# A change to a kernel

A Trainium2 kernel in Tile for eight cores. Each change is traced through the code before it is run; then its result is given, and at the end why.

## The inputs

From the reference program:

~~~python
kernel_name = 'mk_xattn_ffn_d1_seqx_r4_92d52c'
~~~

The reference program's inputs, by name, type and shape, before any split over the cores:

~~~text
x: bfloat16 [16, 256, 512]
ctx_2048: bfloat16 [16, 256, 512]
L0_ffn_W1: bfloat16 [2048, 512]
L0_ffn_W2: bfloat16 [512, 2048]
~~~

## The kernel

This version passes the check below.

~~~python
import numpy as np
from contextlib import ExitStack
import concourse.bass as bass
from concourse import mybir
from concourse.replica_groups import PhysicalAddress, get_dma_mask_from_physical, logical_to_physical_core_id
from concourse.masks import make_identity
F32 = mybir.dt.float32
BF16 = mybir.dt.bfloat16
I16 = mybir.dt.int16
I32 = mybir.dt.int32
ALU = mybir.AluOpType
ACT = mybir.ActivationFunctionType
AX = mybir.AxisListType
P = 128
GROUPS = [list(range(8))]
ALL = ("core_a", "core_b", "hbm")
PSUM = bass.MemoryType.PSUM
def input_shard_spec():
    return {
        "x": (ALL, None, None),
        "ctx_2048": (ALL, None, None),
        "L0_ffn_W1": (ALL, None),
        "L0_ffn_W2": (None, ALL),
    }
REDO = 'res x1 bs hi_ lo_ av ve2 r2 ma mb mx qs xi dq xq fl xc'.split()
LIMIT = 60.0
SEND = (mybir.EngineType.Pool,)
ORDER = """
x0 c0 x1 x2 c1 w2 x3 w1 c2 c3 st0 ag0 ve0 wp11 wab1 rs0 vp0 wc11 ap0 wab2 wp21 sqk0 s000 vc0 s001 st1 e000 ag1
st3 pw vp1 sqk1 s002 e001 vc1 ag3 st2 vp3 s003 e002 ag2 ve wc21 vc3 vp2 e003 s010 rs vc2 ap1 wp10 e010 s011
ap2 pv00 wc10 own sendp sqq2 e011 parts ap3 s012 sqk3 nr00 wp20 e012 s013 sqq3 tot sqk2 mw sqq1 nmk0 s100 e013
th hi10 nmk1 sqq0 e100 s101 hi11 pv01 lo10 tn10 e101 sendw10 lo21 s102 all10 hi21 nr01 nmk2 s103 e102 res0
wc20 tn21 e103 nmk3 lo11 lo_0 s110 bs0 nmq0 e110 s111 nmq1 hi_0 e111 s112 av0 ve20 ma0 mb0 mx0 peakk r20 nmq2
e112 s113 qs0 dq0 nmq3 tn11 sendw11 pv10 hi20 e113 peakq all11 s200 x10 bad flagp s201 nr10 e200 flag xi0 pv11
e201 xq0 fl0 nr11 s202 branch e202 xc0 res1 z00 lo20 lo_1 bs1 th00 hi_1 s203 e203 z01 av1 g00 ve21 x11 ma1 r21
s210 ab00 e210 pv20 mb1 mx1 qs1 xi1 dq1 z02 th01 xq1 fl1 g01 th02 xc1 z03 ab01 g02 th03 s211 z10 ab02 e211 g03
z13 ab03 th10 m10 g10 th13 s212 e212 nr20 s213 z11 g13 e213 ab10 gp0 s300 hm0 tn20 z12 sf0 th11 sb0 g11 pv21
sendw20 sendw21 all20 e300 ab11 th12 nr21 sp0 s301 s302 gi00 e301 gi01 res2 gc00 g12 s303 gc01 e302 ab12 all21
s310 gi03 e303 ab13 dn000 lo_2 gc03 e310 s311 s312 bs2 hi_2 e311 dn001 x12 av2 ve22 gi02 s313 e312 m11 pv30
gc02 mb2 rsb0 r22 ma2 mx2 e313 qs2 gp1 dn002 dq2 xi2 nr30 hm1 sf1 pv31 sb1 xq2 fl2 rsb1 nr31 dn003 xc2 res3
hd1 hd0 z20 y00 bs3 ys00 lo_3 yr00 av3 ve23 mb3 r23 sp1 hi_3 gi10 z21 x13 gc10 g20 ma3 mx3 dq3 gi11 gc11 qs3
xi3 out00 g21 dn100 xq3 ab20 fl3 xc3 dn101 ab21 z30 m12 z33 gi12 gc12 gi13 gc13 gp2 g30 dn102 hm2 g33 sf2 sb2
sp2 ab30 dn103 gi20 gc20 z31 gi22 y10 ys10 gc22 z32 g31 yr10 gi21 gc21 rsb2 hd2 ab31 g32 dn200 gi23 gc23 dn201
ab32 ab33 m13 out10 dn202 gp3 hm3 dn203 sf3 sb3 sp3 y20 ys20 gi30 gc30 yr20 dn300 gi33 gc33 rsb3 gi31 gc31 hd3
gi32 dn301 gc32 dn302 dn303 dn310 out20 dn311 y30 dn312 ys30 dn313 y31 yr30 ys31 yr31 out30 out31
""".split()
class Plan:
    INIT = {"ACT": 2.95, "Pool": 2.1}
    def __init__(self, slots):
        self.ops, self.slots, self.done = {}, slots, []
    def pending(self, name):
        return any(name in o["frees"] and n not in self.done for n, o in self.ops.items())
    def add(self, name, eng, dur, deps, fn, alloc=None, frees=(), bias=0.0):
        assert name not in self.ops, name
        self.ops[name] = dict(
            name=name, eng=eng, dur=dur, deps=list(deps), fn=fn, alloc=alloc, frees=list(frees), bias=bias
        )
    def run(self):
        assert sorted(ORDER) == sorted(self.ops)
        for n in ORDER:
            assert all(d in self.done for d in self.ops[n]["deps"]), n
            self.done.append(n)
            self.ops[n]["fn"]()
class Kernel:
    def __init__(self, tc, ins, outs, es):
        self.tc, self.nc = tc, tc.nc
        self.x, self.ctx, self.w1, self.w2 = ins["x"], ins["ctx_2048"], ins["L0_ffn_W1"], ins["L0_ffn_W2"]
        self.out = outs[0]
        pool = lambda name, bufs, **kw: es.enter_context(tc.tile_pool(name=name, bufs=bufs, **kw))
        self.const = pool("const", 1)
        self.work = pool("work", 2)
        self.small = pool("small", 4)
        self.ps = {tag: pool("ps_" + tag, 2, space=PSUM) for tag in "saf"}
        self.v = {}
    def c(self, name, shape, dt):
        t = self.const.tile(shape, dt, name=name)
        self.v[name] = t
        return t
    def w(self, name, shape, dt, tag):
        if self.redo and self.plan.pending(name):
            return self.v[name]
        t = self.work.tile(shape, dt, tag=tag, name=name)
        self.v[name] = t
        return t
    def s(self, name, n=1, dt=F32):
        if self.redo:
            return self.v[name]
        t = self.const.tile([P, n], dt, name=name)
        self.v[name] = t
        return t
    def p(self, name, shape, dt, tag):
        if self.redo and self.plan.pending(name):
            return self.v[name]
        tag = "f" if self.redo else tag
        t = self.ps[tag].tile(shape, dt, tag=tag, name=name)
        self.v[name] = t
        return t
    def send(self, dst, src, key, pattern="R p f -> S p R f"):
        recv = self.cc.sems[self.sent]
        self.sent += 1
        inc = self.cc.remote_dma_broadcast_einops(dst, src, remote_sem=recv, repeat=pattern)
        self.cc.wait_inc(recv, inc, acquire=[dst])
    def gather(self, every, mine, rows):
        nc, recv = self.nc, self.cc.sems[self.sent]
        self.sent += 1
        for arm in self.tc.SwitchCoreId([mybir.EngineType.Pool, mybir.EngineType.SP]):
            rank = arm.logical % 8
            phys = [logical_to_physical_core_id(arm.logical - rank + r, arm.node_id_4) for r in range(8)]
            masks = [get_dma_mask_from_physical(p, phys[0]) for p in phys]
            if rank:
                to = PhysicalAddress.from_phys(phys[0])
                self.cc.remote_dma(
                    every[:, rank],
                    mine,
                    remote_sem=recv,
                    pid=to.pnc,
                    routing_id=to.rid,
                    dma_engine_mask=masks[rank],
                )
            else:
                self.cc.wait_inc(recv, sum(m.bit_count() for m in masks[1:]), acquire=[every])
                nc.sync.dma_start(out=rows[:, 0], in_=mine)
                nc.sync.dma_start(out=rows[:, 1:8], in_=every[:, 1:8])
    def load(self):
        nc, c = self.nc, self.c
        xr = self.x[:, :, :].rearrange("b (u p) m -> p (b u) m", p=P)
        cr = self.ctx[:, :, :].rearrange("b (u p) m -> p (b u) m", p=P)
        self.xall = c("xall", [P, 4, 512], BF16)
        self.xs = [self.xall[:, t] for t in range(4)]
        self.call = c("call", [P, 4, 512], BF16)
        self.cs = [self.call[:, t] for t in range(4)]
        w1t, w2t = c("w1t", [P, 2, 512], BF16), c("w2t", [P, 4, 256], BF16)
        nc.sync.dma_start(out=self.xs[0], in_=xr[:, 0])
        nc.scalar.dma_start(out=w1t[:], in_=self.w1[:, :].rearrange("(j p) d -> p j d", p=P))
        nc.sync.dma_start(out=self.cs[0], in_=cr[:, 0])
        nc.scalar.dma_start(out=w2t[:], in_=self.w2[:, :].rearrange("(k p) f -> p k f", p=P))
        for t in range(1, 4):
            nc.sync.dma_start(out=self.xs[t], in_=xr[:, t])
        for t in range(1, 4):
            nc.sync.dma_start(out=self.cs[t], in_=cr[:, t])
        self.yall = [c(f"yall{t}", [P, 8, 512], BF16) for t in range(4)]
        half = self.half = c("half", [P, 4], F32)
        nc.gpsimd.memset(half[:], -0.5)
        warm = c("warm", [P, 2], F32)
        nc.scalar.activation(warm[:, 0:1], half[:, 0:1], ACT.Exp)
        idf = c("idf", [P, P], F32)
        make_identity(nc, idf[:])
        self.idb = c("idb", [P, P], BF16)
        nc.vector.tensor_copy(self.idb[:], idf[:])
        self.ones = c("ones", [P, P], F32)
        nc.vector.memset(self.ones[:], 1.0)
        self.blk = c("blk", [P, 28], BF16)
        nc.gpsimd.memset(self.blk[:], 0.0)
        for j in range(4):
            nc.gpsimd.memset(self.blk[32 * j : 32 * j + 32, 12 + j : 13 + j], 1.0)
        self.mv = c("mv", [P, 4, 2], F32)
        self.ve = c("ve", [P, 4], F32)
        self.rs = c("rs", [P, 4], F32)
        self.qall = c("qall", [P, 4, 512], BF16)
        self.qn = [self.qall[:, t] for t in range(4)]
        self.vt = [c(f"vt{t}", [P, 4, 4, 33], BF16) for t in range(4)]
        self.at = [c(f"at{t}", [P, 4, P], BF16) for t in range(4)]
        self.x1 = [c(f"xx{t}", [P, 512], F32) for t in range(4)]
        self.xqt = [c(f"xqt{t}", [P, 4, P], BF16) for t in range(4)]
        self.g = 2 * [c(f"g{t}", [P, 16, P], BF16) for t in range(2)]
        self.gf = 2 * [c(f"gf{t}", [P, 16, P], BF16) for t in range(2)]
        for t in range(4):
            nc.gpsimd.memset(self.vt[t][:, :, :, 32:33], 1.0)
        self.parts = c("parts", [P, 8, 2], F32)
        self.all1 = c("all1", [P, 8, 1024], BF16)
        self.all2 = c("all2", [P, 8, 1024], BF16)
    def plan_norm1(self, t):
        nc, add = self.nc, self.plan.add
        def st():
            nc.vector.bn_stats(self.s(f"st{t}", 6)[:], self.xs[t])
        def ag():
            nc.vector.bn_aggr(self.mv[:, t, :], self.v[f"st{t}"][:])
        def ve():
            nc.gpsimd.tensor_scalar(self.ve[:, t : t + 1], self.mv[:, t, 1:2], 1e-5, None, ALU.add)
        def rs():
            nc.gpsimd.tensor_tensor(self.rs[:, t : t + 1], self.ve[:, t : t + 1], self.half[:, 0:1], ALU.pow)
        def ves():
            nc.gpsimd.tensor_scalar(self.ve[:, 1:4], self.mv[:, 1:4, 1], 1e-5, None, ALU.add)
        def rss():
            nc.gpsimd.tensor_tensor(self.rs[:, 1:4], self.ve[:, 1:4], self.half[:, 0:3], ALU.pow)
        def ap():
            nc.vector.tensor_scalar(
                self.qn[t], self.xs[t], self.mv[:, t, 0:1], self.rs[:, t : t + 1], ALU.subtract, ALU.mult
            )
        def vp():
            vp = self.p(f"vp{t}", [P, 512], BF16, "a")
            for c in range(4):
                nc.tensor.transpose(vp[:, c * P : (c + 1) * P], self.cs[t][:, c * P : (c + 1) * P], self.idb[:])
            self.have.add(f"vp{t}")
        def vc():
            nc.vector.tensor_copy(
                self.vt[t][:, :, :, 0:32], self.v[f"vp{t}"][:].rearrange("p (c h v) -> p c h v", c=4, h=4)
            )
            self.have.add(f"vt{t}")
        add(f"st{t}", "DVE", 0.6, [f"x{t}"] + (["ap0"] if t else []), st)
        add(f"ag{t}", "DVE", 0.08, [f"st{t}"], ag)
        if t == 0:
            add("ve0", "Pool", 0.18, ["ag0"], ve)
            add("rs0", "Pool", 0.51, ["ve0"], rs)
        if t == 3:
            add("ve", "Pool", 0.18, ["ag1", "ag2", "ag3"], ves)
            add("rs", "Pool", 0.52, ["ve"], rss)
        add(f"ap{t}", "DVE", 0.33, ["rs" if t else "rs0"], ap)
        add(f"vp{t}", "PE", 0.43, [f"c{t}"], vp, alloc="a")
        add(f"vc{t}", "DVE", 0.34, [f"vp{t}"], vc, frees=[f"vp{t}"])
        def sq(e, which, src):
            def go():
                sq = self.g["qk".index(which)][:, 4 * t : 4 * t + 4].rearrange("p a b -> p (a b)")
                self.v[f"sq{which}{t}"] = sq
                e.tensor_tensor(sq, src, src, ALU.mult)
            return go
        def nm(which):
            def go():
                if t == 0:
                    self.p("norm" + which, [16, 512], F32, "f")
                nc.tensor.matmul(
                    self.v["norm" + which][:],
                    self.blk[:, 12 - 4 * t : 28 - 4 * t],
                    self.v[f"sq{which}{t}"],
                    start=t == 0,
                    stop=t == 3,
                )
            return go
        add(f"sqq{t}", "DVE", 0.34, [f"ap{t}"], sq(nc.vector, "q", self.qn[t]))
        add(f"sqk{t}", "Pool", 1.11, [f"c{t}", "sendp" if t > 1 else "rs0"], sq(nc.gpsimd, "k", self.cs[t]))
        for w in "qk":
            deps = [f"sq{w}{t}"] + ([f"nm{w}{t-1}"] if t else [f"sq{w}3"])
            add(f"nm{w}{t}", "PE", 0.43, deps, nm(w), alloc=None if t else "f")
    def plan_guard(self):
        nc, add = self.nc, self.plan.add
        def mx(i, which):
            def go():
                if "peaks" not in self.v:
                    self.c("peaks", [16, 2], F32)
                nc.vector.tensor_reduce(self.v["peaks"][:, i : i + 1], self.v["norm" + which][:], AX.X, ALU.max)
            return go
        def bad():
            prod = self.c("prod", [16, 1], F32)
            m = self.v["peaks"]
            nc.vector.tensor_tensor(prod[:], m[:, 0:1], m[:, 1:2], ALU.mult)
            self.c("bad", [16, 1], F32)
            nc.vector.tensor_scalar(self.v["bad"][:], prod[:], LIMIT * abs(LIMIT) * 32.0, None, ALU.is_gt)
        def fl():
            f = self.p("flagp", [1, 1], F32, "f")
            nc.tensor.matmul(f[:], self.v["bad"][:], self.ones[0:16, 0:1], start=True, stop=True)
        def fc():
            nc.vector.tensor_copy(self.c("flag", [1, 1], I32)[:], self.v["flagp"][:])
        def br():
            flag = self.nc.values_load(self.v["flag"][0:1, 0:1])
            with self.tc.If(flag > 0, preferred_fallthrough_block=False, name="guard"):
                self.safe_attention()
        for i, w in enumerate("qk"):
            add("peak" + w, "DVE", 0.6, [f"nm{w}3"], mx(i, w), frees=[f"nm{w}0"])
        add("bad", "DVE", 0.3, ["peakq", "peakk"], bad)
        add("flagp", "PE", 0.1, ["bad"], fl, alloc="f")
        add("flag", "DVE", 0.07, ["flagp"], fc, frees=["flagp"])
        add("branch", ("PE", "ACT", "DVE", "Pool"), 0.3, ["flag", "wc11", "wc21", "own"], br, bias=0.0)
    def safe_attention(self):
        nc, v = self.nc, self.v
        scale = float(1.0 / np.sqrt(32.0))
        def tile_body(t):
            one = bass.ds(t, 1)
            qn, ct = self.w("fqn", [P, 512], BF16, "hi"), self.w("fct", [P, 512], BF16, "lo")
            nc.vector.tensor_copy(qn[:].unsqueeze(1), self.qall[:, one, :])
            nc.vector.tensor_copy(ct[:].unsqueeze(1), self.call[:, one, :])
            vs = self.w("fvs", [P, 4, 4, 33], BF16, "fvs")
            vp = self.p("fvp", [P, 512], BF16, "f")
            for c in range(4):
                cols = slice(c * P, c * P + P)
                nc.tensor.transpose(vp[:, cols], ct[:, cols], self.idb[:])
            nc.vector.memset(vs[:, :, :, 32:33], 1.0)
            nc.vector.tensor_copy(vs[:, :, :, 0:32], vp[:].rearrange("p (c h v) -> p c h v", c=4, h=4))
            at = self.w("fat", [P, 4, P], BF16, "fat")
            with self.tc.For_i(0, 4) as mc:
                qm = self.w("fqm", [P, P], BF16, "m1")
                nc.vector.tensor_copy(qm[:], qn[:, bass.ds(mc * P, P)])
                am = self.w("fam", [P, P], BF16, "m2")
                for j in range(4):
                    rows = slice(32 * j, 32 * j + 32)
                    s = self.p(f"fs{j}", [P, 512], F32, "f")
                    nc.tensor.matmul(s[:], qm[rows, :], ct[rows, :], start=True, stop=True)
                    mx = self.small.tile([P, 1], F32, tag="fmx", name=f"fmx{j}")
                    nc.vector.tensor_reduce(mx[:], s[:], AX.X, ALU.max)
                    nc.vector.tensor_scalar(mx[:], mx[:], -scale, None, ALU.mult)
                    e = self.w(f"fe{j}", [P, 512], BF16, "fe")
                    nc.scalar.activation(e[:], s[:], ACT.Exp, bias=mx[:], scale=scale)
                    ep = self.p(f"fp{j}", [P, 512], BF16, "f")
                    for c in range(4):
                        nc.tensor.transpose(ep[:, c * P : (c + 1) * P], e[:, c * P : (c + 1) * P], self.idb[:])
                    et = self.w(f"ft{j}", [P, 512], BF16, "ft")
                    nc.vector.tensor_copy(et[:], ep[:])
                    o = self.p(f"fo{j}", [P, 33], F32, "f")
                    for c in range(4):
                        nc.tensor.matmul(o[:], et[:, c * P : (c + 1) * P], vs[:, c, j, :], start=c == 0, stop=c == 3)
                    rd = self.small.tile([P, 1], F32, tag="frd", name=f"frd{j}")
                    nc.vector.reciprocal(rd[:], o[:, 32:33])
                    nc.vector.tensor_scalar(am[:, rows], o[:, 0:32], rd[:], None, ALU.mult)
                nc.vector.tensor_copy(at[:, bass.ds(mc, 1), :], am[:].unsqueeze(1))
            xp = self.p("fx", [P, 512], BF16, "f")
            for mc in range(4):
                nc.tensor.transpose(xp[:, mc * P : (mc + 1) * P], at[:, mc, :], self.idb[:])
            nc.vector.tensor_tensor(self.xall[:, one, :], self.xall[:, one, :], xp[:].unsqueeze(1), ALU.add)
        with self.tc.For_i(0, 4) as t:
            tile_body(t)
        have = self.have
        for t in range(4):
            nc.vector.memset(self.cs[t], 0.0)
            if f"vt{t}" in have:
                nc.vector.memset(self.vt[t][:, :, :, 0:32], 0.0)
            elif f"vp{t}" in have:
                nc.vector.memset(v[f"vp{t}"][:], 0.0)
            for pr in range(2):
                if f"at{t}{pr}" in have:
                    nc.vector.memset(self.at[t][:, :, pr * 64 : pr * 64 + 64], 0.0)
                elif f"pv{t}{pr}" in have:
                    nc.vector.memset(v[f"pv{t}{pr}"][:], 0.0)
                    nc.vector.memset(v[f"pv{t}{pr}"][:, :, :, 32:33], 1.0)
                else:
                    for c in range(4):
                        if f"e{t}{pr}{c}" in have:
                            nc.vector.memset(v[f"pexp{t}{pr}"][:, c], 1.0)
                        elif f"s{t}{pr}{c}" in have:
                            nc.vector.memset(v[f"s{t}{pr}{c}"][:], 0.0)
        self.redo = True
        for name in list(self.plan.done):
            if name[:-1] in REDO:
                self.plan.ops[name]["fn"]()
        self.redo = False
    def plan_weights(self):
        nc, add, v = self.nc, self.plan.add, self.v
        flat = lambda w: v[f"w{w}t"][:].rearrange("p a b -> p (a b)")
        def ab(w):
            def go():
                if w == 1:
                    self.c("part", [P, 2], F32)
                nc.scalar.activation(
                    self.w(f"junk{w}", [P, 1024], BF16, "ab8")[:], flat(w), ACT.Abs, accum_out=v["part"][:, w - 1 : w]
                )
            return go
        def pw():
            nc.tensor.matmul(self.p("pw", [P, 2], F32, "f")[:], self.ones[:], v["part"][:], start=True, stop=True)
        def own():
            nc.vector.tensor_copy(self.c("own", [P, 2], F32)[:], v["pw"][:])
        def sendp():
            self.send(self.parts[:], v["own"][:], "parts")
        def tot():
            nc.vector.tensor_reduce(self.s("tot", 2)[:], self.parts[:].rearrange("p r f -> p f r"), AX.X, ALU.add)
        def mw():
            self.mw = self.s("mw", 2)
            nc.vector.tensor_scalar(self.mw[:], v["tot"][:], 1.0 / (2048 * 512), 1e-5, ALU.mult, ALU.max)
        def th():
            nc.vector.tensor_scalar(self.s("th", 2)[:], self.mw[:], 0.5, None, ALU.mult)
            nc.vector.tensor_scalar(self.s("nth", 2)[:], self.mw[:], -0.5, None, ALU.mult)
        def tp(w, h):
            def go():
                pt = self.p(f"wp{w}{h}", [P, 512], BF16, "f")
                src = flat(w)
                for k in range(4):
                    o = h * 512 + k * P if w == 1 else k * 256 + h * P
                    nc.tensor.transpose(pt[:, k * P : (k + 1) * P], src[:, o : o + P], self.idb[:])
            return go
        def cp(w, h):
            def go():
                nc.vector.tensor_copy(self.c(f"wc{w}{h}", [P, 512], BF16)[:], v[f"wp{w}{h}"][:])
            return go
        def hi(w, h):
            def go():
                t = self.w(f"hi{w}{h}", [P, 512], BF16, "hi")
                nc.vector.tensor_scalar(t[:], v[f"wc{w}{h}"][:], v["th"][:, w - 1 : w], None, ALU.is_gt)
            return go
        def lo(w, h):
            def go():
                t = self.w(f"lo{w}{h}", [P, 512], BF16, "lo")
                nc.vector.tensor_scalar(t[:], v[f"wc{w}{h}"][:], v["nth"][:, w - 1 : w], None, ALU.is_lt)
            return go
        def tn(w, h):
            def go():
                t = self.c(f"mine{w}{h}", [P, 512], BF16)
                nc.vector.tensor_tensor(t[:], v[f"hi{w}{h}"][:], v[f"lo{w}{h}"][:], ALU.subtract)
            return go
        def sw(w, h):
            def go():
                every = (self.all1, self.all2)[w - 1]
                self.send(every[:, :, h * 512 : h * 512 + 512], v[f"mine{w}{h}"][:], f"all{w}{h}")
            return go
        add("wab1", "ACT", 1.04, ["w1"], ab(1))
        add("wab2", "ACT", 1.04, ["w2", "wab1"], ab(2))
        add("pw", "PE", 0.1, ["wab1", "wab2"], pw, alloc="f")
        add("own", "DVE", 0.07, ["pw"], own, frees=["pw"])
        add("sendp", "Pool", 0.1, ["own"], sendp)
        add("parts", "DMA", 0.6, ["sendp"], lambda: None)
        add("tot", "DVE", 0.09, ["parts"], tot)
        add("mw", "DVE", 0.07, ["tot"], mw)
        add("th", "DVE", 0.14, ["mw"], th)
        last = "sendp"
        for w in (1, 2):
            for h in range(2):
                n = f"{w}{h}"
                add("wp" + n, "PE", 0.43, [f"w{w}"], tp(w, h), alloc="f")
                add("wc" + n, "DVE", 0.33, ["wp" + n], cp(w, h), frees=["wp" + n])
                add("hi" + n, "DVE", 0.26, ["wc" + n, "th"], hi(w, h), alloc="hi")
                add("lo" + n, "DVE", 0.26, ["wc" + n, "th"], lo(w, h), alloc="lo")
                add("tn" + n, "DVE", 0.33, ["hi" + n, "lo" + n], tn(w, h), frees=["hi" + n, "lo" + n])
                add("sendw" + n, "Pool", 0.1, ["tn" + n, last], sw(w, h), bias=40.0 if w == 1 else 0.0)
                add("all" + n, "DMA", 3.2, ["sendw" + n], lambda: None)
                last = "sendw" + n
    def plan_attention(self, t):
        nc, add, v = self.nc, self.plan.add, self.v
        def sc(pr, c):
            def go():
                s = self.p(f"s{t}{pr}{c}", [P, 2, 512], F32, "s")
                for i in range(2):
                    rows = slice(32 * (pr * 2 + i), 32 * (pr * 2 + i) + 32)
                    nc.tensor.matmul(
                        s[:, i, :],
                        self.cs[t][rows, c * P : (c + 1) * P],
                        self.qn[t][rows, :],
                        start=True,
                        stop=True,
                    )
                self.have.add(f"s{t}{pr}{c}")
            return go
        def ex(pr, c):
            def go():
                if c == 0:
                    self.w(f"pexp{t}{pr}", [P, 4, 2, 512], BF16, "pexp")
                nc.scalar.activation(
                    v[f"pexp{t}{pr}"][:, c], v[f"s{t}{pr}{c}"][:], ACT.Exp, scale=float(1.0 / np.sqrt(32.0))
                )
                self.have.add(f"e{t}{pr}{c}")
            return go
        def pv(pr):
            def go():
                pv = self.p(f"pv{t}{pr}", [P, 2, 4, 33], F32, "a")
                pexp = v[f"pexp{t}{pr}"]
                for i in range(2):
                    for mc in range(4):
                        for c in range(4):
                            nc.tensor.matmul(
                                pv[:, i, mc, :],
                                pexp[:, c, i, mc * P : (mc + 1) * P],
                                self.vt[t][:, c, pr * 2 + i, :],
                                start=c == 0,
                                stop=c == 3,
                            )
                self.have.add(f"pv{t}{pr}")
            return go
        def nr(pr):
            def go():
                pv = v[f"pv{t}{pr}"]
                rd = self.small.tile([P, 2, 4, 1], F32, tag="rd", name=f"rd{t}{pr}")
                nc.vector.reciprocal(rd[:], pv[:, :, :, 32:33])
                nc.vector.tensor_tensor(
                    self.at[t][:].rearrange("p m (i c) -> p i m c", c=32)[:, pr * 2 : pr * 2 + 2],
                    pv[:, :, :, 0:32],
                    rd[:].to_broadcast([P, 2, 4, 32]),
                    ALU.mult,
                )
                self.have.add(f"at{t}{pr}")
            return go
        for pr in range(2):
            for c in range(4):
                n = f"{t}{pr}{c}"
                add("s" + n, "PE", 0.35, [f"ap{t}", f"c{t}"] + self.last_s, sc(pr, c), alloc="s")
                add("e" + n, "ACT", 0.91, ["s" + n] + self.last_e, ex(pr, c), alloc=None if c else "pexp", frees=["s" + n])
                self.last_s, self.last_e = ["s" + n], ["e" + n]
            add(f"pv{t}{pr}", "PE", 0.95, [f"e{t}{pr}3", f"vc{t}"], pv(pr), alloc="a", frees=[f"e{t}{pr}0"])
            add(f"nr{t}{pr}", "DVE", 0.6, [f"pv{t}{pr}"], nr(pr), frees=[f"pv{t}{pr}"])
    def plan_quant1(self, t):
        nc, add, v = self.nc, self.plan.add, self.v
        def res():
            x1p, at = self.p(f"res{t}", [P, 512], F32, "a"), self.at[t]
            nc.tensor.matmul(x1p[:], self.idb[:], self.xs[t], start=True, stop=False, skip_group_check=True)
            for mc in range(4):
                nc.tensor.matmul(
                    x1p[:, mc * P : (mc + 1) * P], at[:, mc, :], self.idb[:], start=False, stop=mc == 3, skip_group_check=True
                )
        def x1():
            nc.scalar.copy(self.x1[t][:], v[f"res{t}"][:])
        def st():
            nc.vector.bn_stats(self.s(f"bs{t}", 6)[:], v[f"res{t}"][:])
        def hi():
            nc.vector.tensor_reduce(self.s(f"hi_{t}")[:], v[f"res{t}"][:], AX.X, ALU.max)
        def lo():
            nc.vector.tensor_reduce(self.s(f"lo_{t}")[:], v[f"res{t}"][:], AX.X, ALU.min)
        def ag():
            nc.vector.bn_aggr(self.s(f"mv2{t}", 2)[:], v[f"bs{t}"][:])
        def ve():
            nc.gpsimd.tensor_scalar(self.s(f"ve2{t}")[:], v[f"mv2{t}"][:, 1:2], 1e-5, None, ALU.add)
        def r2():
            nc.gpsimd.tensor_tensor(self.s(f"r2{t}")[:], v[f"ve2{t}"][:], self.half[:, 0:1], ALU.pow)
        def ma():
            nc.vector.tensor_scalar(
                self.s(f"ma{t}")[:], v[f"hi_{t}"][:], v[f"mv2{t}"][:, 0:1], 1.0 / 127.0, ALU.subtract, ALU.mult
            )
        def mb():
            nc.vector.tensor_scalar(
                self.s(f"mb{t}")[:], v[f"lo_{t}"][:], v[f"mv2{t}"][:, 0:1], -1.0 / 127.0, ALU.subtract, ALU.mult
            )
        def mx():
            floor = float(1e-5 * np.sqrt(1e-5) / 127.0)
            nc.vector.tensor_scalar(self.s(f"mx{t}")[:], v[f"ma{t}"][:], v[f"mb{t}"][:], floor, ALU.max, ALU.max)
        def qs():
            nc.vector.reciprocal(self.s(f"qs{t}")[:], v[f"mx{t}"][:])
        def xi():
            nc.vector.tensor_scalar(
                self.w(f"xi{t}", [P, 512], I16, "xi")[:], self.x1[t][:], v[f"mv2{t}"][:, 0:1], v[f"qs{t}"][:], ALU.subtract, ALU.mult
            )
        def dq():
            nc.gpsimd.tensor_scalar(
                self.s(f"dq{t}")[:], v[f"mx{t}"][:], v[f"r2{t}"][:], self.mw[:, 0:1], ALU.mult, ALU.mult
            )
        def xq():
            nc.vector.tensor_scalar(self.w(f"xq{t}", [P, 512], BF16, "xq")[:], v[f"xi{t}"][:], v[f"dq{t}"][:], None, ALU.mult)
        def fl():
            pt = self.p(f"fl{t}", [P, 512], BF16, "a")
            for k in range(4):
                nc.tensor.transpose(pt[:, k * P : (k + 1) * P], v[f"xq{t}"][:, k * P : (k + 1) * P], self.idb[:])
        def xc():
            nc.vector.tensor_copy(self.xqt[t][:], v[f"fl{t}"][:].rearrange("p (k n) -> p k n", k=4))
        add(f"res{t}", "PE", 0.55, [f"nr{t}0", f"nr{t}1"], res, alloc="a")
        add(f"x1{t}", "ACT", 0.48, [f"lo_{t}", f"hi_{t}", f"bs{t}"], x1, frees=[f"res{t}"])
        add(f"bs{t}", "DVE", 0.6, [f"res{t}"], st, frees=[f"res{t}"])
        add(f"hi_{t}", "DVE", 0.6, [f"res{t}"], hi, frees=[f"res{t}"])
        add(f"lo_{t}", "DVE", 0.6, [f"res{t}"], lo, frees=[f"res{t}"])
        add(f"av{t}", "DVE", 0.08, [f"bs{t}"], ag)
        add(f"ve2{t}", "Pool", 0.18, [f"av{t}"], ve)
        add(f"r2{t}", "Pool", 0.51, [f"ve2{t}"], r2)
        add(f"ma{t}", "DVE", 0.13, [f"hi_{t}", f"av{t}"], ma)
        add(f"mb{t}", "DVE", 0.13, [f"lo_{t}", f"av{t}"], mb)
        add(f"mx{t}", "DVE", 0.13, [f"ma{t}", f"mb{t}"], mx)
        add(f"qs{t}", "DVE", 0.08, [f"mx{t}"], qs)
        add(f"xi{t}", "DVE", 0.46, [f"qs{t}", f"x1{t}"], xi, alloc="xi")
        add(f"dq{t}", "Pool", 0.32, [f"mx{t}", f"r2{t}", "mw"], dq)
        add(f"xq{t}", "DVE", 0.27, [f"xi{t}", f"dq{t}"], xq, alloc="xq", frees=[f"xi{t}"])
        add(f"fl{t}", "PE", 0.3, [f"xq{t}"], fl, alloc="a", frees=[f"xq{t}"])
        add(f"xc{t}", "DVE", 0.34, [f"fl{t}"], xc, frees=[f"fl{t}"], bias=(30.0, 20.0, 10.0, 0.0)[t])
    def plan_ffn(self, t):
        nc, add, v = self.nc, self.plan.add, self.v
        late = t >= 2
        n = 8 if t == 2 else 4
        parts = 16 // n
        g, gf = self.g[t], self.gf[t]
        gain = 1.0 if late else 0.5
        place = ("DVE", "ACT", "DVE", "ACT") if late else ("DVE", "Pool", "Pool", "Pool")
        def up(q):
            def go():
                z = self.p(f"z{t}{q}", [P, n, P], F32, "s" if late else "f")
                for i in range(n):
                    f = q * n + i
                    r, j = f % 8, f // 8
                    for k in range(4):
                        o = j * 512 + k * P
                        nc.tensor.matmul(z[:, i, :], self.all1[:, r, o : o + P], self.xqt[t][:, k, :], start=k == 0, stop=k == 3)
            return go
        def tanh(q):
            def go():
                nc.scalar.activation(self.w(f"th{t}{q}", [P, n, P], F32, "tanh")[:], v[f"z{t}{q}"][:], ACT.Tanh, scale=0.5)
            return go
        def gg(q):
            def go():
                nc.vector.scalar_tensor_tensor(
                    g[:, q * n : q * n + n], v[f"th{t}{q}"][:], 1.0, v[f"z{t}{q}"][:], ALU.add, ALU.mult
                )
            return go
        def silu(q):
            def go():
                nc.scalar.activation(g[:, q * n : q * n + n], v[f"z{t}{q}"][:], ACT.Silu)
            return go
        def ab(q):
            def go():
                rn = self.w(f"rn{t}{q}", [P, 4, P], BF16, f"rn{t % 2}")
                a = self.w(f"ab{t}{q}", [P, n, P], BF16, f"ab{n}") if n == 8 or q else rn
                nc.vector.tensor_scalar(a[:].bitcast(I16), g[:, q * n : q * n + n].bitcast(I16), 0x7FFF, None, ALU.bitwise_and)
                if n == 8:
                    b = self.w(f"af{t}{q}", [P, 4, P], BF16, "af") if q else rn
                    nc.vector.tensor_tensor(b[:], a[:, 0:4], a[:, 4:8], ALU.max)
                    a = b
                if q:
                    nc.vector.tensor_tensor(rn[:], v[f"run{t}"][:], a[:], ALU.max)
                v[f"run{t}"] = rn
            return go
        def m1():
            run = v[f"run{t}"]
            m2 = self.w(f"m2{t}", [P, 2, P], BF16, "m2")
            nc.vector.tensor_tensor(m2[:], run[:, 0:2], run[:, 2:4], ALU.max)
            nc.vector.scalar_tensor_tensor(
                self.w(f"m1{t}", [P, P], BF16, "m1")[:], m2[:, 0], 1e-5 / gain, m2[:, 1], ALU.max, ALU.max
            )
        def gp():
            nc.tensor.transpose(self.p(f"gp{t}", [P, P], BF16, "a")[:], v[f"m1{t}"][:], self.idb[:])
        def hm():
            nc.vector.tensor_reduce(self.s(f"hm{t}")[:], v[f"gp{t}"][:], AX.X, ALU.max)
        def sf():
            nc.vector.reciprocal(self.s(f"sf{t}")[:], v[f"hm{t}"][:])
        def sb():
            nc.vector.tensor_scalar(self.s(f"sb{t}", 1, BF16)[:], v[f"sf{t}"][:], 127.0, None, ALU.mult)
        def sp():
            nc.tensor.transpose(self.p(f"sp{t}", [P, P], BF16, "a")[:], v[f"sb{t}"][:].to_broadcast([P, P]), self.idb[:])
        def rsb():
            nc.vector.reciprocal(self.s(f"rsb{t}")[:], v[f"sb{t}"][:])
        def hd():
            nc.vector.tensor_scalar(self.s(f"hd{t}")[:], v[f"rsb{t}"][:], self.mw[:, 1:2], gain, ALU.mult, ALU.mult)
        def gi(q):
            def go():
                i = self.w(f"gi{t}{q}", [P, 4, P], I16, "gi")
                nc.vector.tensor_tensor(
                    i[:], g[:, q * 4 : q * 4 + 4], v[f"sp{t}"][:].unsqueeze(1).to_broadcast([P, 4, P]), ALU.mult
                )
            return go
        def gc(q):
            def go():
                copy = {"DVE": nc.vector.tensor_copy, "Pool": nc.gpsimd.tensor_copy, "ACT": nc.scalar.copy}[place[q]]
                copy(gf[:, q * 4 : q * 4 + 4], v[f"gi{t}{q}"][:])
            return go
        halves = 2 if t == 3 else 1
        width = 512 // halves
        def dn(h, q):
            def go():
                if q == 0:
                    self.p(f"o2{t}{h}", [P, width], F32, "f")
                for f in range(q * 4, q * 4 + 4):
                    r, j = f % 8, f // 8
                    nc.tensor.matmul(
                        v[f"o2{t}{h}"][:],
                        gf[:, f, :],
                        self.all2[:, r, j * 512 + h * width : j * 512 + h * width + width],
                        start=f == 0,
                        stop=f == 15,
                    )
            return go
        def y(h):
            def go():
                nc.vector.scalar_tensor_tensor(
                    self.c(f"y{t}{h}", [P, width], BF16)[:],
                    v[f"o2{t}{h}"][:],
                    v[f"hd{t}"][:],
                    self.x1[t][:, h * width : (h + 1) * width],
                    ALU.mult,
                    ALU.add,
                )
            return go
        def ys(h):
            def go():
                o = self.out[:, :, :].rearrange("(r b) (u p) m -> p b u r m", b=2, p=P)
                cols = slice(h * width, (h + 1) * width)
                self.gather(self.yall[t][:, :, cols], v[f"y{t}{h}"][:], o[:, t // 2, t % 2, :, cols])
            return go
        for q in range(parts):
            base = [f"all1{q * 2 // parts}", f"xc{t}", "branch"] + (["e313"] if late else [])
            add(f"z{t}{q}", "PE", 0.066 * n * 4, base, up(q), alloc="s" if late else "f")
            if late:
                add(f"g{t}{q}", "ACT", 0.12 * n, [f"z{t}{q}", "x13"] + ([f"g{t}0"] if q else []), silu(q), alloc=None if q else f"g{t % 2}", frees=[f"z{t}{q}"])
            else:
                add(f"th{t}{q}", "ACT", 0.48, [f"z{t}{q}"], tanh(q), alloc="tanh")
                add(f"g{t}{q}", "DVE", 0.61, [f"th{t}{q}"] + ([f"g{t}0"] if q else []), gg(q), alloc=None if q else f"g{t % 2}", frees=[f"z{t}{q}", f"th{t}{q}"])
            add(f"ab{t}{q}", "DVE", 0.95 if n == 8 else 0.55, [f"g{t}{q}"] + ([f"ab{t}{q-1}"] if q else []), ab(q))
        add(f"m1{t}", "DVE", 0.4, [f"ab{t}{parts-1}"], m1)
        add(f"gp{t}", "PE", 0.1, [f"m1{t}"], gp, alloc="a")
        add(f"hm{t}", "DVE", 0.2, [f"gp{t}"], hm, frees=[f"gp{t}"])
        add(f"sf{t}", "DVE", 0.08, [f"hm{t}"], sf)
        add(f"sb{t}", "DVE", 0.07, [f"sf{t}"], sb)
        add(f"sp{t}", "PE", 0.1, [f"sb{t}"], sp, alloc="a")
        add(f"rsb{t}", "DVE", 0.07, [f"sb{t}"], rsb)
        add(f"hd{t}", "DVE", 0.13, [f"rsb{t}", "mw"], hd)
        for q in range(4):
            add(f"gi{t}{q}", "DVE", 0.33, [f"sp{t}"], gi(q), alloc="gi", frees=[f"sp{t}", f"g{t}0"])
            length = {"DVE": 0.2, "Pool": 0.55, "ACT": 0.48}[place[q]]
            deps = [f"gi{t}{q}"] + ([f"gc{t}0"] if q else [])
            add(f"gc{t}{q}", place[q], length, deps, gc(q), alloc=None if q else f"gf{t % 2}", frees=[f"gi{t}{q}"])
        for h in range(halves):
            for q in range(4):
                deps = [f"gc{t}{q}", f"all2{q // 2}"] + ([f"dn{t}{h}{q-1}"] if q else [f"dn{t}{h-1}3"] if h else [])
                add(f"dn{t}{h}{q}", "PE", 1.05 / halves, deps, dn(h, q), alloc="f" if q == 0 else None, frees=[f"gc{t}0"])
            add(f"y{t}{h}", "DVE", 0.66 / halves, [f"dn{t}{h}3", f"hd{t}"], y(h), frees=[f"dn{t}{h}0"])
            order = ["sendw21"] if t == 0 else [f"ys{t-1}0"] if h == 0 else [f"ys{t}{h-1}"]
            if t > 0 and h == 0:
                order = [f"ys{t-1}0"]
            add(f"ys{t}{h}", "Pool", 0.1, [f"y{t}{h}"] + order, ys(h))
            add(f"yr{t}{h}", "DMA", 3.0 / halves, [f"ys{t}{h}"], lambda: None)
            add(f"out{t}{h}", "DMA", 3.1 / halves, [f"yr{t}{h}"], lambda: None, bias=5.0 * (3 - t))
    def build(self):
        self.plan = plan = Plan({"s": 2, "a": 2, "f": 2, "pexp": 2, "xi": 2, "hi": 2, "lo": 2, "xq": 2, "tanh": 2, "gi": 2, "g0": 1, "g1": 1, "gf0": 1, "gf1": 1})
        for i, (n, d) in enumerate(
            [("x0", 2.2), ("w1", 3.1), ("c0", 3.55), ("w2", 4.3), ("x1", 4.75), ("x2", 5.15), ("x3", 5.5), ("c1", 5.95), ("c2", 6.35), ("c3", 6.75)]
        ):
            plan.add(n, "LD" + n, d, [], lambda: None)
        for t in range(4):
            self.plan_norm1(t)
        self.plan_guard()
        self.plan_weights()
        for t in range(4):
            self.plan_attention(t)
        for t in range(4):
            self.plan_quant1(t)
            self.plan_ffn(t)
        return plan
    def run(self):
        self.load()
        self.redo = False
        self.have, self.last_s, self.last_e, self.sent = set(), [], [], 0
        plan = self.build()
        E = mybir.EngineType
        outs = [self.parts[:], self.all1[:], self.all2[:]] + [y[:] for y in self.yall]
        with self.tc.collective(replica_groups=GROUPS, shared_outs=outs, sems=10) as self.cc:
            with self.tc.manual_schedule(engines={E.PE, E.Activation, E.DVE, E.Pool}):
                plan.run()
def kernel(tc, ins, outs):
    with ExitStack() as es:
        Kernel(tc, ins, outs, es).run()
~~~

## The check

Each version is built for the chip and then run in the instruction-level simulator with its race detector on. The run must end, and the outputs must be finite and agree with the reference within bounds. A version can fail by a data race, a semaphore race, a deadlock, NaN or inf, wrong values, a read of memory that it has not written, or a refusal by the build. The simulator fills memory that was never written with NaN and refuses most reads of bytes that still belong to an earlier tile. Tile gives a tile its slot at its first write; tiles of one tag take their slots in the order in which the code first writes them, while other ready work may be reordered; a deadlock over slots is found when the kernel is built.

## Change 1, to the kernel above

~~~diff
--- before.py
+++ after.py
@@ -26,23 +26,24 @@
 LIMIT = 60.0
 SEND = (mybir.EngineType.Pool,)
 ORDER = """
-x0 c0 x1 x2 c1 w2 x3 w1 c2 c3 st0 ag0 ve0 wp11 wab1 rs0 vp0 wc11 ap0 wab2 wp21 sqk0 s000 vc0 s001 st1 e000 ag1
-st3 pw vp1 sqk1 s002 e001 vc1 ag3 st2 vp3 s003 e002 ag2 ve wc21 vc3 vp2 e003 s010 rs vc2 ap1 wp10 e010 s011
-ap2 pv00 wc10 own sendp sqq2 e011 parts ap3 s012 sqk3 nr00 wp20 e012 s013 sqq3 tot sqk2 mw sqq1 nmk0 s100 e013
-th hi10 nmk1 sqq0 e100 s101 hi11 pv01 lo10 tn10 e101 sendw10 lo21 s102 all10 hi21 nr01 nmk2 s103 e102 res0
-wc20 tn21 e103 nmk3 lo11 lo_0 s110 bs0 nmq0 e110 s111 nmq1 hi_0 e111 s112 av0 ve20 ma0 mb0 mx0 peakk r20 nmq2
-e112 s113 qs0 dq0 nmq3 tn11 sendw11 pv10 hi20 e113 peakq all11 s200 x10 bad flagp s201 nr10 e200 flag xi0 pv11
-e201 xq0 fl0 nr11 s202 branch e202 xc0 res1 z00 lo20 lo_1 bs1 th00 hi_1 s203 e203 z01 av1 g00 ve21 x11 ma1 r21
-s210 ab00 e210 pv20 mb1 mx1 qs1 xi1 dq1 z02 th01 xq1 fl1 g01 th02 xc1 z03 ab01 g02 th03 s211 z10 ab02 e211 g03
-z13 ab03 th10 m10 g10 th13 s212 e212 nr20 s213 z11 g13 e213 ab10 gp0 s300 hm0 tn20 z12 sf0 th11 sb0 g11 pv21
-sendw20 sendw21 all20 e300 ab11 th12 nr21 sp0 s301 s302 gi00 e301 gi01 res2 gc00 g12 s303 gc01 e302 ab12 all21
-s310 gi03 e303 ab13 dn000 lo_2 gc03 e310 s311 s312 bs2 hi_2 e311 dn001 x12 av2 ve22 gi02 s313 e312 m11 pv30
-gc02 mb2 rsb0 r22 ma2 mx2 e313 qs2 gp1 dn002 dq2 xi2 nr30 hm1 sf1 pv31 sb1 xq2 fl2 rsb1 nr31 dn003 xc2 res3
-hd1 hd0 z20 y00 bs3 ys00 lo_3 yr00 av3 ve23 mb3 r23 sp1 hi_3 gi10 z21 x13 gc10 g20 ma3 mx3 dq3 gi11 gc11 qs3
-xi3 out00 g21 dn100 xq3 ab20 fl3 xc3 dn101 ab21 z30 m12 z33 gi12 gc12 gi13 gc13 gp2 g30 dn102 hm2 g33 sf2 sb2
-sp2 ab30 dn103 gi20 gc20 z31 gi22 y10 ys10 gc22 z32 g31 yr10 gi21 gc21 rsb2 hd2 ab31 g32 dn200 gi23 gc23 dn201
-ab32 ab33 m13 out10 dn202 gp3 hm3 dn203 sf3 sb3 sp3 y20 ys20 gi30 gc30 yr20 dn300 gi33 gc33 rsb3 gi31 gc31 hd3
-gi32 dn301 gc32 dn302 dn303 dn310 out20 dn311 y30 dn312 ys30 dn313 y31 yr30 ys31 yr31 out30 out31
+c0 x0 c2 w1 w2 x1 c1 x2 x3 c3 wz wu12 st0 ag0 ve0 wab1 wp10 rs0 vp0 wc10 ap0 wab2 sqk0 wp11 s000 st1 s001 e000
+st2 st3 pw sqk1 vp1 s002 e001 ag2 ag1 vc0 own ag3 s003 e002 sendp ve vc1 rs parts wc11 vp2 sqq0 s010 e003 ap2
+sqk2 tot mw th ap1 vp3 s011 e010 lo10 sqk3 hi10 ap3 wp20 s012 e011 tn10 sendw10 nmk0 vc2 all10 lo11 e012 s013
+hi11 tn11 pv00 sendw11 sqq1 e013 vc3 nmk1 sqq2 nr00 pv01 sqq3 all11 wc20 nr01 nmk2 s100 nmk3 res0 lo20 peakk
+e100 hi_0 s101 s102 nmq0 e101 bs0 wu3 lo_0 nmq1 e102 s103 av0 nmq2 mb0 ve20 nmq3 ma0 x10 peakq wp21 r20 s110
+mx0 e103 qs0 wu30 dq0 xi0 wu7 wu2 pv10 xq0 e110 bad s111 nr10 s112 fl0 hi20 e111 xc0 flagp wu38 s113 flag wc21
+e112 lo21 wu39 branch s200 z00 e113 hi21 tn21 e200 tn20 s201 sendw20 pv11 all20 sendw21 th00 s202 g00 z03 e201
+ab00 s203 e202 nr11 th03 wu35 s210 res1 g03 e203 all21 bs1 z02 e210 s211 av1 pv20 ve21 hi_1 r21 lo_1 th02 s212
+e211 nr20 z01 g02 x11 s213 mb1 e212 wu36 ma1 th01 mx1 s300 dq1 qs1 e213 xi1 g01 wu34 wu19 xq1 wu14 s301 pv21
+e300 ab01 ab02 s302 nr21 e301 fl1 s303 xc1 res2 e302 ab03 m10 s310 hi_2 z10 e303 bs2 gp0 e310 av2 hm0 z11 ma2
+lo_2 ve22 r22 th10 mb2 x12 g10 s311 s312 mx2 sf0 e311 qs2 pv30 dq2 sb0 sp0 xi2 nr30 th11 z12 e312 xq2 fl2 g11
+ab10 s313 th12 e313 z13 xc2 g12 z20 ab11 th13 g13 ab12 z21 gi03 rsb0 gi00 gc00 gc03 ab13 m11 dn000 gi02 gi01
+gc01 hd0 gp1 hm1 pv31 gc02 sf1 sb1 nr31 sp1 dn001 gi10 res3 gi11 gc10 dn002 gi12 hi_3 gc11 bs3 gc12 dn100 av3
+ma3 ve23 r23 dn101 gi13 lo_3 mb3 gc13 mx3 dn102 x13 dq3 qs3 g20 xi3 dn103 xq3 g21 rsb1 ab20 fl3 xc3 dn003 ab21
+z31 m12 z30 y00 ys00 hd1 y10 g30 gp2 yr00 wu27 g31 ys10 hm2 yr10 sf2 sb2 ab30 wu21 sp2 gi20 z33 rsb2 gi23 g33
+z32 gc20 gi22 out00 gc22 ab31 gc23 g32 dn200 gi21 ab32 gc21 wu20 dn201 ab33 m13 out10 gp3 hd2 hm3 dn202 sf3
+sb3 sp3 rsb3 gi30 wu24 hd3 dn203 gc30 gi31 gc31 dn300 gi33 y20 dn301 gc33 ys20 gi32 yr20 gc32 wu22 dn302 dn303
+dn310 y30 ys30 dn311 dn312 yr30 out20 dn313 y31 ys31 yr31 out30 out31
 """.split()
 class Plan:
     INIT = {"ACT": 2.95, "Pool": 2.1}
@@ -56,7 +57,7 @@
             name=name, eng=eng, dur=dur, deps=list(deps), fn=fn, alloc=alloc, frees=list(frees), bias=bias
         )
     def run(self):
-        assert sorted(ORDER) == sorted(self.ops)
+        assert sorted(ORDER) == sorted(n for n in self.ops if n in ORDER or not n.startswith("wu"))
         for n in ORDER:
             assert all(d in self.done for d in self.ops[n]["deps"]), n
             self.done.append(n)
@@ -139,6 +140,8 @@
         for t in range(1, 4):
             nc.sync.dma_start(out=self.cs[t], in_=cr[:, t])
         self.yall = [c(f"yall{t}", [P, 8, 512], BF16) for t in range(4)]
+        self.fill = c("fill", [P, 512], BF16)
+        nc.vector.memset(self.fill[:].bitcast(F32), 1.0)
         half = self.half = c("half", [P, 4], F32)
         nc.gpsimd.memset(half[:], -0.5)
         warm = c("warm", [P, 2], F32)
@@ -206,7 +209,7 @@
             add("ve", "Pool", 0.18, ["ag1", "ag2", "ag3"], ves)
             add("rs", "Pool", 0.52, ["ve"], rss)
         add(f"ap{t}", "DVE", 0.33, ["rs" if t else "rs0"], ap)
-        add(f"vp{t}", "PE", 0.43, [f"c{t}"], vp, alloc="a")
+        add(f"vp{t}", "PE", 0.265, [f"c{t}"], vp, alloc="a")
         add(f"vc{t}", "DVE", 0.34, [f"vp{t}"], vc, frees=[f"vp{t}"])
         def sq(e, which, src):
             def go():
@@ -230,7 +233,7 @@
         add(f"sqk{t}", "Pool", 1.11, [f"c{t}", "sendp" if t > 1 else "rs0"], sq(nc.gpsimd, "k", self.cs[t]))
         for w in "qk":
             deps = [f"sq{w}{t}"] + ([f"nm{w}{t-1}"] if t else [f"sq{w}3"])
-            add(f"nm{w}{t}", "PE", 0.43, deps, nm(w), alloc=None if t else "f")
+            add(f"nm{w}{t}", "PE", 0.265, deps, nm(w), alloc=None if t else "f")
     def plan_guard(self):
         nc, add = self.nc, self.plan.add
         def mx(i, which):
@@ -265,7 +268,7 @@
         scale = float(1.0 / np.sqrt(32.0))
         def tile_body(t):
             one = bass.ds(t, 1)
-            qn, ct = self.w("fqn", [P, 512], BF16, "hi"), self.w("fct", [P, 512], BF16, "lo")
+            qn, ct = self.w("fqn", [P, 512], BF16, "fqn"), self.w("fct", [P, 512], BF16, "fct")
             nc.vector.tensor_copy(qn[:].unsqueeze(1), self.qall[:, one, :])
             nc.vector.tensor_copy(ct[:].unsqueeze(1), self.call[:, one, :])
             vs = self.w("fvs", [P, 4, 4, 33], BF16, "fvs")
@@ -401,7 +404,7 @@
         for w in (1, 2):
             for h in range(2):
                 n = f"{w}{h}"
-                add("wp" + n, "PE", 0.43, [f"w{w}"], tp(w, h), alloc="f")
+                add("wp" + n, "PE", 0.265, [f"w{w}"], tp(w, h), alloc="f")
                 add("wc" + n, "DVE", 0.33, ["wp" + n], cp(w, h), frees=["wp" + n])
                 add("hi" + n, "DVE", 0.26, ["wc" + n, "th"], hi(w, h), alloc="hi")
                 add("lo" + n, "DVE", 0.26, ["wc" + n, "th"], lo(w, h), alloc="lo")
@@ -466,10 +469,10 @@
         for pr in range(2):
             for c in range(4):
                 n = f"{t}{pr}{c}"
-                add("s" + n, "PE", 0.35, [f"ap{t}", f"c{t}"] + self.last_s, sc(pr, c), alloc="s")
+                add("s" + n, "PE", 0.3, [f"ap{t}", f"c{t}"] + self.last_s, sc(pr, c), alloc="s")
                 add("e" + n, "ACT", 0.91, ["s" + n] + self.last_e, ex(pr, c), alloc=None if c else "pexp", frees=["s" + n])
                 self.last_s, self.last_e = ["s" + n], ["e" + n]
-            add(f"pv{t}{pr}", "PE", 0.95, [f"e{t}{pr}3", f"vc{t}"], pv(pr), alloc="a", frees=[f"e{t}{pr}0"])
+            add(f"pv{t}{pr}", "PE", 0.8, [f"e{t}{pr}3", f"vc{t}"], pv(pr), alloc="a", frees=[f"e{t}{pr}0"])
             add(f"nr{t}{pr}", "DVE", 0.6, [f"pv{t}{pr}"], nr(pr), frees=[f"pv{t}{pr}"])
     def plan_quant1(self, t):
         nc, add, v = self.nc, self.plan.add, self.v
@@ -523,7 +526,7 @@
                 nc.tensor.transpose(pt[:, k * P : (k + 1) * P], v[f"xq{t}"][:, k * P : (k + 1) * P], self.idb[:])
         def xc():
             nc.vector.tensor_copy(self.xqt[t][:], v[f"fl{t}"][:].rearrange("p (k n) -> p k n", k=4))
-        add(f"res{t}", "PE", 0.55, [f"nr{t}0", f"nr{t}1"], res, alloc="a")
+        add(f"res{t}", "PE", 0.53, [f"nr{t}0", f"nr{t}1"], res, alloc="a")
         add(f"x1{t}", "ACT", 0.48, [f"lo_{t}", f"hi_{t}", f"bs{t}"], x1, frees=[f"res{t}"])
         add(f"bs{t}", "DVE", 0.6, [f"res{t}"], st, frees=[f"res{t}"])
         add(f"hi_{t}", "DVE", 0.6, [f"res{t}"], hi, frees=[f"res{t}"])
@@ -538,7 +541,7 @@
         add(f"xi{t}", "DVE", 0.46, [f"qs{t}", f"x1{t}"], xi, alloc="xi")
         add(f"dq{t}", "Pool", 0.32, [f"mx{t}", f"r2{t}", "mw"], dq)
         add(f"xq{t}", "DVE", 0.27, [f"xi{t}", f"dq{t}"], xq, alloc="xq", frees=[f"xi{t}"])
-        add(f"fl{t}", "PE", 0.3, [f"xq{t}"], fl, alloc="a", frees=[f"xq{t}"])
+        add(f"fl{t}", "PE", 0.265, [f"xq{t}"], fl, alloc="a", frees=[f"xq{t}"])
         add(f"xc{t}", "DVE", 0.34, [f"fl{t}"], xc, frees=[f"fl{t}"], bias=(30.0, 20.0, 10.0, 0.0)[t])
     def plan_ffn(self, t):
         nc, add, v = self.nc, self.plan.add, self.v
@@ -682,14 +685,23 @@
             if t > 0 and h == 0:
                 order = [f"ys{t-1}0"]
             add(f"ys{t}{h}", "Pool", 0.1, [f"y{t}{h}"] + order, ys(h))
-            add(f"yr{t}{h}", "DMA", 3.0 / halves, [f"ys{t}{h}"], lambda: None)
-            add(f"out{t}{h}", "DMA", 3.1 / halves, [f"yr{t}{h}"], lambda: None, bias=5.0 * (3 - t))
+            add(f"yr{t}{h}", f"NET{t}{h}", 3.1, [f"ys{t}{h}"], lambda: None)
+            add(f"out{t}{h}", "DMA", 2.9 / halves, [f"yr{t}{h}"], lambda: None, bias=5.0 * (3 - t))
+    def plan_warm(self):
+        def wu(i):
+            def go():
+                w = self.ps["a"].tile([P, 512], F32, tag="a", name=f"wu{i}")
+                self.nc.tensor.matmul(w[:], self.fill[:, 0:P], self.fill[:], start=True, stop=True)
+            return go
+        for i in range(40):
+            self.plan.add(f"wu{i}", "PE", 0.263, ["wz"], wu(i), alloc="a", frees=[f"wu{i}"])
     def build(self):
         self.plan = plan = Plan({"s": 2, "a": 2, "f": 2, "pexp": 2, "xi": 2, "hi": 2, "lo": 2, "xq": 2, "tanh": 2, "gi": 2, "g0": 1, "g1": 1, "gf0": 1, "gf1": 1})
         for i, (n, d) in enumerate(
-            [("x0", 2.2), ("w1", 3.1), ("c0", 3.55), ("w2", 4.3), ("x1", 4.75), ("x2", 5.15), ("x3", 5.5), ("c1", 5.95), ("c2", 6.35), ("c3", 6.75)]
+            [("wz", 0.6), ("x0", 2.2), ("w1", 3.1), ("c0", 3.55), ("w2", 4.3), ("x1", 4.75), ("x2", 5.15), ("x3", 5.5), ("c1", 5.95), ("c2", 6.35), ("c3", 6.75)]
         ):
             plan.add(n, "LD" + n, d, [], lambda: None)
+        self.plan_warm()
         for t in range(4):
             self.plan_norm1(t)
         self.plan_guard()
~~~

### Trace

1. The hunks in order.
   - ORDER is rewritten: new emission order, plus `wz` and 18 `wu` names. This decides slot turnover in tags s, a, f, pexp, hi, lo, gi and tanh.
   - The assert in `run` lets unused `wu` ops be absent.
   - `load` adds the `fill` tile, [128,512] bf16, memset through an F32 view on VectorE.
   - Several `dur` numbers change (vp, nm, wp, s, pv, res, fl).
   - The fallback's `fqn`/`fct` move from tags hi/lo to tags of their own.
   - `yr`/`out` get new labels and durations.
   - `plan_warm` adds 40 ops that take PSUM tag a; `build` adds `wz`.

2. `dur`, `eng`, `alloc` and `bias` are stored by `add`, but `run` only reads `deps` and `fn`, and `pending` reads `frees`. The duration and label edits therefore emit nothing.

3. `fill[:].bitcast(F32)` is [128,256] fp32. Each 1.0 is 0x3F800000, so the bf16 pairs are 0.0 and 1.0: all 1024 bytes are written and finite. The write is in `load`, ahead of every `wu`. The matmul takes 128 stationary columns and 512 moving columns, both from SBUF at partition 0. Its output is 512 fp32, exactly one 2 KiB bank, which the Trainium skill's PSUM page permits for one matmul. Nothing reads the result, and `start=True` needs no earlier bits.

4. Space. Const is about 135 KB per partition (yall 32768, all1+all2 32768, g+gf 16384, the rest smaller) and work about 53 KB (pexp 16384). Growth is 1024 for `fill` and 4096 for `fqn`/`fct`, giving about 193 KB. The SBUF page gives roughly 208 KiB usable, so this closes. PSUM is unchanged: s 4 banks, a 2, f 2, and the `wu` tile fits one bank.

5. Does ORDER hold every op, with dependencies first?
   - Start: `ap0` precedes st1..st3; `ag2 ag1 ag3` precede `ve`; `rs` precedes `ap2 ap1 ap3`; `sendp` precedes sqk2 and sqk3.
   - Middle: `tot mw th` precede `lo10 hi10`; `wc11` precedes `lo11`; `sqk3` precedes `nmk0` and `sqq3` precedes `nmq0`; `r20` and `mx0` precede `dq0`.
   - Weights: `tn20` precedes `sendw20`, which precedes `sendw21`.
   - Late: `x13` precedes `g20`, `e313` precedes `z20`, `dn003` precedes `y00`, `dn103` and `hd1` precede `y10`, `hd3` precedes `y30`.
   - The s and e chains keep their sequence. No assertion is found to fire.

6. Can tag a ask for a third slot whose release lies later in the program? Walk:
   - wu12 is freed by its own write. vp0, vp1 live (2); vc0, vc1; vp2, vp3 (2); vc2 then pv00 (vp3, pv00); vc3, nr00, pv01, nr01, res0.
   - wu3 comes while res0 is live: 2. lo_0 and x10 then end res0, before wu30, wu7, wu2. pv10, nr10, fl0, xc0, then wu38, wu39: one at a time.
   - After the branch: pv11, nr11, wu35, res1, pv20 (2), nr20, x11, wu36, then wu34, wu19, wu14, pv21, nr21, fl1, xc1, res2, gp0 (2).
   - pv30 and sp0 (2), nr30, fl2 with sp0 (2), xc2. `gi01` is sp0's last reader and precedes gp1.
   - pv31, nr31, sp1, res3 (2). gi13 and x13 precede fl3. gp2 with wu27 (2), hm2, wu21, sp2; `gi21` precedes wu20; gp3, hm3, sp3 with wu24 (2); `gi32` precedes wu22. It never reaches three.

7. Tag f: wp11 with pw; wp20 with normk, wc20, peakk; normq, peakq, wp21, flagp, flag, wc21. At `branch` nothing in f is live, so the fallback has both slots. Later z02 follows g03; z01 joins z02; z11 joins z10; z12 follows g10; z13 follows g11. dn000 follows g12 and g13. o200 and o210 coexist and end at y00 and y10, before dn200. dn300 joins o220; dn310 follows y20. Maximum two.

8. Tags s and pexp: s002 follows e000, s310 follows e302, s200 joins s113 after e112. z20 and z21 follow e313; z31 and z30 follow g20 and g21; z33 and z32 follow g31 and g30. pexp20 begins at e200 with pexp11 live and pexp10 already consumed by pv10; pexp21 follows pv11; pexp30 follows pv20 and pv21. gi never exceeds two: `gi02 gi01 gc01`, `gi11 gi12` after gc10, `gi23 gi22` after gc20. th01 follows g03 and g02.

9. The branch moved. hi20, lo20 and lo21 are live there, since `tn21` and `tn20` come later. Would the fallback overwrite or wait on them? `self.w("fqn", ..., "fqn")` and `"fct"` now own their tags, so no hi/lo slot is requested inside the If.

10. Does `safe_attention` match the new progress? All vt are present. at00, at01 and at10 are in `have` and get zeroed. For pair 11, e110..e112 are present, so pexp11 slices are set to 1.0; s113 is present and set to 0.0, and e113 follows the branch. The key `pv11` is absent. Tiles 2 and 3 have zeroed ctx, so exp gives 1 and vt gives 0 over a ones column: a zero contribution.

11. Redo: done contains the whole quant chain for tile 0, from res0 to xc0, each in dependency order. `"wu3"[:-1]` is "wu" and `"hi20"[:-1]` is "hi2", neither in REDO. res0 and fl0 are no longer pending and take f tiles, both free. lo_0, hi_0 and the other small tiles are reused by `s`.

12. Semaphores: sends run sendp 0, sendw10 1, sendw11 2, sendw20 3, sendw21 4, then ys00, ys10, ys20, ys30, ys31 as 5 to 9. That fills `sems=10`, one each, in the same order on all cores. The `wu` ops take none.

13. Shared g: sqq uses g[0] and sqk uses g[1]. nmq3 precedes g00, and nmk3 precedes g10. g20 follows every gi0x, g30 follows every gi1x. For gf, gc20 follows dn003 and gc30 follows dn103. Readers are all emitted before the overwriting ops, so Tile's tracking gives the waits.

14. Weighing: no fault was met. The riskiest new access is a `wu` write into tag a beside a live tile such as res0, gp2 or sp3. The walk in step 6 closes it, with at most two live and every freeing reader earlier in ORDER. The forecast is a pass, with the remaining doubt in the builder's handling of result tiles that nothing reads.

Verdict before the run: it passes the check (chance of passing: 87 in 100).

### Result

The version passed the check.

## Why change 1 passed

A near version deadlocked:

~~~text
concourse.bass_interp.DeadlockException: Deadlock detected!
Tile fct_578 (needed by I-564, BassTileConditionalBlock from kernel.py::258) is waiting for a slot of tag 'lo' of pool 'work' (bufs=2); all of that tag's slots are held by lo20_417, lo21_553.
If the tiles on a line above must be live at the same time, raise bufs= for their tag or give some of them another tag.
Core 0, ins I-744, InstMatmult from kernel.py::422 deadlocked waiting for instruction I-711, InstMemset from kernel.py::315 to complete in instruction I-744
Core 0, ins I-744, InstMatmult from kernel.py::422 deadlocked waiting for instruction I-564, BassTileConditionalBlock from kernel.py::258 to start in instruction I-744
[cut]
~~~

From that version to this one:

~~~diff
--- before.py
+++ after.py
@@ -269,5 +269,5 @@
         def tile_body(t):
             one = bass.ds(t, 1)
-            qn, ct = self.w("fqn", [P, 512], BF16, "hi"), self.w("fct", [P, 512], BF16, "lo")
+            qn, ct = self.w("fqn", [P, 512], BF16, "fqn"), self.w("fct", [P, 512], BF16, "fct")
             nc.vector.tensor_copy(qn[:].unsqueeze(1), self.qall[:, one, :])
             nc.vector.tensor_copy(ct[:].unsqueeze(1), self.call[:, one, :])
~~~

It holds at `branch`. The new ORDER emits `lo20`, `hi20` and `lo21` before `branch` and `tn21`, `tn20` after it. At the If both slots of tag "lo" are therefore held by tiles whose last readers are later instructions, and "hi" has one slot held.

The fallback inside the If asks for `fct`. With `self.w("fct", [P, 512], BF16, "fct")` it takes a tag that nobody else uses.

In the near version the same line read `"lo"`, and the message names the result: tile fct waits for "a slot of tag 'lo' of pool 'work' (bufs=2)", held by lo20 and lo21. Their release needs `tn20` and `tn21`, which come after the conditional block, and the block cannot be placed until `fct` has a slot. The two versions differ only in the line that allocates `fqn` and `fct`. The rule is Tile's, shown by the code and the message: a slot request inside the If must not depend on a reader that has to come after it, as `tn20` and `tn21` do here under `manual_schedule`. It is found at build, so no program reaches a chip.

The previous kernel had the old "hi"/"lo" tags too. Its ORDER put `tn21` and `tn11` before `branch` and `lo20` after it, leaving only `hi20` held.

The trace in hindsight. Step 9 decided it, naming hi20, lo20 and lo21 as live at the branch and the new tags as the closing line; the near message confirms that for lo.

Step 1's "18 `wu` names" is false: ORDER holds 17. Its "new labels" is true of `yr` alone: `out` keeps the label "DMA" and changes only its duration, which emits nothing either way. Step 8's "`gi11 gi12` after gc10" and "`gi23 gi22` after gc20" are false: `gi11` is emitted before `gc10`, and `gi23` before `gc20`. Each pair still leaves at most two gi tiles live, so the conclusion stands. Step 4's space figures hold when recounted, with 5120 bytes of growth.

The pass settles step 14's doubt about result tiles that nothing reads: the builder accepts the `wu` tiles.

To carry over. When a reordering moves a conditional block, list for each pool tag of which it asks a new slot the tiles still live at that point whose last reader has to come after the block; if they fill `bufs`, the block cannot get its slot.
